# A change to a kernel

A Trainium2 kernel in Tile. Each change is traced through the code before it is run; then its result is given, and at the end why.

## The inputs

From the reference program:

~~~python
kernel_name = 'mk_seq_preln_d1_jaxref_r4_43890f'
_drawn_inputs = setup_inputs
def setup_inputs(seed: int=0):
    np.random.seed(seed)
    _w = jnp.asarray
    def _L0_attn_setup():
        import jax, jax.numpy as jnp
        import numpy as np
        HEADS = 32
        key = jax.random.key(seed)
        ks = jax.random.split(key, 5)
        H = 1024
        B, S = (2, 512)
        w_scale = 1.0 / np.sqrt(H)
        return {'x': jax.random.normal(ks[0], (B, S, H), dtype=jnp.float32), 'attn_qkvw': jax.random.normal(ks[1], (H, 3 * H), dtype=jnp.float32) * w_scale, 'attn_qkvb': jax.random.normal(ks[2], (3 * H,), dtype=jnp.float32) * 0.02, 'attn_ow': jax.random.normal(ks[3], (H, H), dtype=jnp.float32) * w_scale, 'attn_ob': jax.random.normal(ks[4], (H,), dtype=jnp.float32) * 0.02}
    _L0_attn_in = _L0_attn_setup()
    def _L0_ffn_setup():
        import jax, jax.numpy as jnp
        import numpy as np
        D = 1024
        F = 2752
        B, S = (4, 512)
        key = jax.random.key(seed)
        k_x, k_g, k_u, k_d = jax.random.split(key, 4)
        scale = 0.02
        return {'x': jax.random.normal(k_x, (B, S, D), dtype=jnp.float32), 'W_gate': jax.random.normal(k_g, (F, D), dtype=jnp.float32) * scale, 'W_up': jax.random.normal(k_u, (F, D), dtype=jnp.float32) * scale, 'W_down': jax.random.normal(k_d, (D, F), dtype=jnp.float32) * scale}
    _L0_ffn_in = _L0_ffn_setup()
    _d = {'L0_attn_x': _L0_attn_in['x'], 'L0_attn_attn_qkvw': _L0_attn_in['attn_qkvw'], 'L0_attn_attn_qkvb': _L0_attn_in['attn_qkvb'], 'L0_attn_attn_ow': _L0_attn_in['attn_ow'], 'L0_attn_attn_ob': _L0_attn_in['attn_ob'], 'L0_ffn_W_gate': _L0_ffn_in['W_gate'], 'L0_ffn_W_up': _L0_ffn_in['W_up'], 'L0_ffn_W_down': _L0_ffn_in['W_down']}
    _x0 = _d['L0_attn_x']
    _d['L0_attn_x'] = jax.random.normal(jax.random.fold_in(jax.random.key(seed), 1), (2, 1024, 1024), dtype=_x0.dtype)
    del _x0
    return _d
def setup_inputs(seed=0):
    import zlib
    import numpy as np
    out = dict(_drawn_inputs(seed))
    spreads = {}
    factors = {'L0_attn_attn_qkvb': 2.756, 'L0_attn_attn_ob': 2.815}
    for name, (base, spread) in spreads.items():
        noise = np.random.default_rng([zlib.crc32(name.encode()), seed]).standard_normal(out[name].shape)
        drawn = base * np.exp(spread * noise) if base else spread * noise
        out[name] = jnp.asarray(drawn.astype(out[name].dtype))
    for name, factor in factors.items():
        out[name] = (out[name] * factor).astype(out[name].dtype)
    return out
~~~

## The kernel

This version passes the check below. Lines that stand in the diff are not repeated here, as marked.

~~~python
import math
from contextlib import ExitStack
import concourse.bass as bass
import concourse.tile as tile
from concourse import mybir
from concourse._compat import with_exitstack
from concourse.masks import make_identity
F32 = mybir.dt.float32
F32R = mybir.dt.float32r
AF = mybir.ActivationFunctionType
ALU = mybir.AluOpType
AX = mybir.AxisListType
P = 128
HEADS = 32
HD = 32
NH = 512
EPS = 1e-5
PART = 4
DRAM = bass.MemoryType.DRAM
class Steps:
    def __init__(self):
# ... lines 22 to 49 stand in the diff
    tc: tile.TileContext,
    x: bass.AP,
    w_qk: bass.AP,
    w_v: bass.AP,
    b_qk: bass.AP,
    b_v: bass.AP,
    w_o: bass.AP,
    b_o: bass.AP,
    w_gu: bass.AP,
    w_gu_tail: bass.AP,
    w_dn: bass.AP,
    out: bass.AP,
):
    nc = tc.nc
    B, S, H = x.shape
    G = w_qk.shape[0]
# ... lines 66 to 71 stand in the diff
    FT = F - NFULL * P
    assert 2 * FT == P
# ... lines 74 to 80 stand in the diff
    dram = ctx.enter_context(tc.tile_pool(name="dram", bufs=1, space=DRAM))
    psum = ctx.enter_context(tc.tile_pool(name="psum", bufs=1, space=bass.MemoryType.PSUM))
    def ltile(shape, tag, bufs, name, dt=F32):
        return lin.tile(shape, dt, tag=tag, bufs=bufs, name=name)
    def T(name):
# ... lines 86 to 97 stand in the diff
        return const.tile(shape, F32, tag=tag, bufs=bufs, name=name)
    ident = const.tile([P, P], F32, tag="ident", name="ident")
    make_identity(nc, ident)
# ... lines 101 to 128 stand in the diff
        sd = small([P, 1], "sd", 3, f"sd_{name}")
# ... lines 130 to 151 stand in the diff
            nc.sync.dma_start(tiles[t], x[b, t * P : (t + 1) * P, :])
        def norm(t):
# ... lines 154 to 176 stand in the diff
            ps = st[w, s]
            nc.tensor.matmul(
                ps, wqk[b, g][:, w, kc, :], xnT[b, s][:, kc, :], start=(kc == 0), stop=(kc == KC - 1)
            )
            if kc < KC - 1:
                return
            bias = bqk_t[:, w * G + g : w * G + g + 1]
            full = Sm(f"qf_{b}_{g}_{w}_{s}")
            if w == 0:
                nc.vector.tensor_scalar(full, ps, bias, SCALE, ALU.add, ALU.mult)
            else:
                nc.scalar.activation(full, ps, AF.Identity, bias=bias, scale=1.0)
            hi = Sm(f"hi_{b}_{g}_{w}_{s}", F32R)
# ... lines 190 to 199 stand in the diff
                    last = w == 1 and s == NS - 1 and kc == KC - 1
# ... lines 201 to 221 stand in the diff
            nc.tensor.matmul(
                st["ps"],
                xnT[b, t // TB][:, kc, (t % TB) * P : (t % TB + 1) * P],
                st["w"][kc // 4][:, kc % 4, :],
                start=(kc == 0),
                stop=(kc == KC - 1),
            )
            if kc < KC - 1:
# ... lines 230 to 246 stand in the diff
            nc.gpsimd.memset(t[:, kt, :, 1, :], 1.0)
# ... lines 248 to 286 stand in the diff
                nc.tensor.matmul(
                    ps[:, s * NH : (s + 1) * NH],
                    self.q[i][:, qt * P : (qt + 1) * P],
                    self.k[i][:, s * NH : (s + 1) * NH],
                    start=True,
                    stop=True,
                )
            c = i * NT + qt
            nc.vector.tensor_reduce(self.nm[:, c : c + 1], ps, AX.X, ALU.max, negate=True)
        def spread(self):
# ... lines 297 to 309 stand in the diff
                nc.tensor.matmul(
                    ps[:, s * NH : (s + 1) * NH],
                    self.k[i][:, kt * P : (kt + 1) * P],
                    self.q[i][:, s * NH : (s + 1) * NH],
# ... lines 314 to 361 stand in the diff
            nxt = pairs[k + 1] if k + 1 < len(pairs) else None
            rows = []
# ... lines 364 to 478 stand in the diff
            if kc == 0:
                st["ps", which] = lps(f"pg_{b}_{blk}_{c}_{which}")
            ps = st["ps", which]
            nc.tensor.matmul(
                ps, w[:, which, kc, :], st["xT"][:, kc, :], start=(kc == 0), stop=(kc == KC - 1)
            )
            if kc < KC - 1:
                return
            if which == 0:
                sg = Sm(f"sg_{b}_{blk}_{c}")
                if tail:
                    nc.scalar.activation(sg[FT:], ps[:FT], AF.Silu)
# ... lines 491 to 516 stand in the diff
            if ci == 0:
                st["pd"] = lps(f"pd_{b}_{blk}_{pi}_{hf}_{t}")
            r = slice(FT, P) if c == NFULL else slice(0, P)
# ... lines 520 to 539 stand in the diff
        for c in chunks:
            if c % PART == 0:
                q.add(lambda pi=c // PART: alloc_h(pi))
# ... lines 543 to 602 stand in the diff
    from concourse.bass_utils import run_bass_kernel_spmd
    x = np.ascontiguousarray(inputs["L0_attn_x"])
    qkvw = np.asarray(inputs["L0_attn_attn_qkvw"])
    qkvb = np.asarray(inputs["L0_attn_attn_qkvb"])
    ow = np.asarray(inputs["L0_attn_attn_ow"])
    ob = np.ascontiguousarray(inputs["L0_attn_attn_ob"])
    wg = np.asarray(inputs["L0_ffn_W_gate"])
    wu = np.asarray(inputs["L0_ffn_W_up"])
    wd = np.asarray(inputs["L0_ffn_W_down"])
    H = x.shape[-1]
    F = wg.shape[0]
    G = KC = H // P
    NF = F // P
    gu = np.stack([wg, wu])
    arrays = {
        "in_x": x,
        "in_w_qk": np.ascontiguousarray(
            qkvw[:, : 2 * H].reshape(KC, P, 2, G, P).transpose(3, 1, 2, 0, 4)
        ),
        "in_w_v": np.ascontiguousarray(
            qkvw[:, 2 * H :].reshape(KC, P, H).transpose(1, 0, 2)
        ),
        "in_b_qk": np.ascontiguousarray(qkvb[: 2 * H].reshape(2 * G, P).T),
        "in_b_v": np.ascontiguousarray(qkvb[2 * H :]),
        "in_w_o": np.ascontiguousarray(ow.reshape(KC, P, H).transpose(1, 0, 2)),
        "in_b_o": ob,
        "in_w_gu": np.ascontiguousarray(
            gu[:, : NF * P].reshape(2, NF, P, KC, P).transpose(1, 4, 0, 3, 2)
        ),
        "in_w_gu_tail": np.ascontiguousarray(
            gu[:, NF * P :].reshape(2, F - NF * P, KC, P).transpose(3, 2, 0, 1)
        ).reshape(P, KC, 2 * (F - NF * P)),
        "in_w_dn": np.ascontiguousarray(wd.T),
    }
    nc = bacc.Bacc("TRN2", target_bir_lowering=False, num_devices=1, dynamic_dma_scratch_size=1024)
    args = [
        nc.dram_tensor(name, a.shape, mybir.dt.from_np(a.dtype), kind="ExternalInput").ap()
        for name, a in arrays.items()
    ]
    args.append(nc.dram_tensor("out_0", x.shape, F32, kind="ExternalOutput").ap())
    with tile.TileContext(nc) as tc:
        preln_block_kernel(tc, *args)
    r = run_bass_kernel_spmd(nc, [arrays], core_ids=[0])
    return r.results[0]["out_0"]
~~~

## The check

Each version is built for the chip and then run in the instruction-level simulator with its race detector on. The run must end, and the outputs must be finite and agree with the reference within bounds. A version can fail by a data race, a semaphore race, a deadlock, NaN or inf, wrong values, a read of memory that it has not written, or a refusal by the build. The simulator fills memory that was never written with NaN and refuses most reads of bytes that still belong to an earlier tile. Tile gives a tile its slot at its first write; tiles of one tag take their slots in the order in which the code first writes them, while other ready work may be reordered; a deadlock over slots is found when the kernel is built. The race detector takes semaphore waits and drains, with what follows from them, as order. Queue order serves between TensorE's matmuls and transposes, except in the row-tile case below; on another engine it does not order a compute instruction's write after an earlier compute instruction's read, whatever the distance. It also counts as data races, when nothing orders them, two engines on one PSUM bank and 32-partition quadrant, reads included; two matmuls from different row tiles of one tiling mode into one bank and quadrant; and two Pool instructions in which different Q7 cores both read or both write the same 16 partitions, the cores being counted from each operand's start partition. A wait on an engine's compute instruction covers its earlier compute instructions. Most reads of SBUF or PSUM bytes last written under another tensor's name are refused, padding included.

## Change 1, to the kernel above

~~~diff
--- before.py
+++ after.py
@@ -22,28 +22,59 @@
         self.items = []
     def add(self, fn, cost=0.0, needs=None, gives=None):
         self.items.append((fn, cost, needs, gives))
+    def slack(self, cost):
+        self.items.append((lambda: None, cost, None, None))
     @property
     def cost(self):
         return sum(i[1] for i in self.items)
-def interleave(done, *queues):
-    at = [0] * len(queues)
-    spent = [0.0] * len(queues)
-    total = [max(q.cost, 1e-9) for q in queues]
-    while True:
-        left = [i for i, q in enumerate(queues) if at[i] < len(q.items)]
-        if not left:
-            return
-        for i in sorted(left, key=lambda i: spent[i] / total[i]):
-            fn, cost, needs, gives = queues[i].items[at[i]]
-            if needs is None or needs in done:
-                fn()
-                at[i] += 1
-                spent[i] += cost
-                if gives is not None:
-                    done.add(gives)
-                break
-        else:
-            raise RuntimeError("the steps wait for each other")
+class Emitter:
+    def __init__(self):
+        self.done = set()
+        self.clock = 0.0
+        self.put_off = []
+    def later(self, delay, fn, gives=None):
+        self.put_off.append((self.clock + delay, len(self.put_off), fn, gives))
+    def settle(self, everything=False):
+        while True:
+            due = [p for p in self.put_off if p is not None and (everything or p[0] <= self.clock)]
+            if not due:
+                return
+            first = min(due, key=lambda p: p[:2])
+            self.put_off[self.put_off.index(first)] = None
+            first[2]()
+            if first[3] is not None:
+                self.done.add(first[3])
+    def run(self, *queues, side=()):
+        spent = {id(q): 0.0 for q in (*side, *queues)}
+        total = {id(q): max(q.cost, 1e-9) for q in (*side, *queues)}
+        while any(q.items for q in queues):
+            left = [q for q in (*side, *queues) if q.items]
+            for q in sorted(left, key=lambda q: spent[id(q)] / total[id(q)]):
+                fn, cost, needs, gives = q.items[0]
+                if needs is None or needs in self.done:
+                    q.items.pop(0)
+                    fn()
+                    spent[id(q)] += cost
+                    self.clock += cost
+                    if gives is not None:
+                        self.done.add(gives)
+                    self.settle()
+                    break
+            else:
+                waiting = [p for p in self.put_off if p is not None]
+                assert waiting, ("the steps wait for each other", [q.items[0][2] for q in left])
+                self.clock = min(p[0] for p in waiting)
+                self.settle()
+class Stream:
+    def __init__(self, bufs):
+        self.bufs, self.loads, self.at = bufs, [], 0
+    def next(self):
+        if self.at < len(self.loads):
+            self.at += 1
+            self.loads[self.at - 1]()
+    def begin(self):
+        for _ in range(self.bufs):
+            self.next()
 @with_exitstack
 def preln_block_kernel(
     ctx: ExitStack,
@@ -66,6 +97,7 @@
     KC = H // P
     NT = S // P
     NS = S // NH
+    NHF = H // NH
     TB = NH // P
     NFULL = w_gu.shape[0]
     F = w_dn.shape[0]
@@ -74,7 +106,8 @@
     HPG = P // HD
     PAIRS = HEADS // 2
     SCALE = 1.0 / math.sqrt(HD)
-    MM4, MM1 = 853.0, 213.0
+    MM4, MM1 = 855.0, 230.0
+    QTR = 4
     const = ctx.enter_context(tc.tile_pool(name="const", bufs=1))
     lin = ctx.enter_context(tc.tile_pool(name="lin", bufs=1))
     att = ctx.enter_context(tc.tile_pool(name="att", bufs=1))
@@ -86,12 +119,16 @@
         return ltile([P, KC, NH], "T", 2, name)
     def D(name):
         return ltile([P, 4, NH], "D", 3, name)
+    def Hs(name):
+        return ltile([P, 4, NH], "H", 2, name)
     def W(name):
         return ltile([P, 2, KC, P], "W", 2, name)
     def X(name):
         return ltile([P, H], "X", 6, name)
     def Sm(name, dt=F32):
         return ltile([P, NH], "S" if dt == F32 else "Sr", 3, name, dt)
+    def Pt(name):
+        return att.tile([P, S], F32, tag="p", bufs=8, name=name)
     def lps(name, shape=(P, NH)):
         return psum.tile(list(shape), F32, tag="lin", bufs=2, name=name)
     def small(shape, tag, bufs, name):
@@ -101,28 +138,24 @@
     eps_t = const.tile([P, 1], F32, tag="eps", name="eps_t")
     nc.vector.memset(eps_t, EPS)
     bqk_t = const.tile([P, 2 * G], F32, tag="bqk", name="bqk_t")
-    nc.sync.dma_start(bqk_t, b_qk)
-    bo_t = const.tile([P, H], F32, tag="bo", name="bo_t")
-    nc.sync.dma_start(bo_t, b_o.partition_broadcast(P))
+    def dtile(shape, name):
+        return dram.tile(shape, F32, tag=name, name=name)
     dq = {
-        (b, g, w, hl): dram.tile([P, S], F32, tag=f"dq{b}_{g}_{w}_{hl}", name=f"dq{b}_{g}_{w}_{hl}")
+        (b, g, w): dtile([2, P, S], f"dq{b}_{g}_{w}")
         for b in range(B)
         for g in range(G)
         for w in range(2)
-        for hl in range(2)
     }
-    dv = {
-        (b, hf): dram.tile([S, NH], F32, tag=f"dv{b}_{hf}", name=f"dv{b}_{hf}")
-        for b in range(B)
-        for hf in range(H // NH)
-    }
-    dctx = [dram.tile([H, S], F32, tag=f"dctx{b}", name=f"dctx{b}") for b in range(B)]
-    dsum = [dram.tile([HEADS, S], F32, tag=f"dsum{b}", name=f"dsum{b}") for b in range(B)]
-    drec = [dram.tile([HEADS, S], F32, tag=f"drec{b}", name=f"drec{b}") for b in range(B)]
-    done = set()
-    def layernorm(src, dst, name):
-        st = small([P, H // NH, nc.vector.BN_STATS_DIM], "st", 3, f"st_{name}")
-        for i in range(H // NH):
+    dv = {(b, hf): dtile([S, NH], f"dv{b}_{hf}") for b in range(B) for hf in range(NHF)}
+    dctx = {(b, i): dtile([H // QTR, S], f"dctx{b}_{i}") for b in range(B) for i in range(QTR)}
+    dsum = {(b, i): dtile([HEADS // QTR, S], f"dsum{b}_{i}") for b in range(B) for i in range(QTR)}
+    drec = {(b, i): dtile([HEADS // QTR, S], f"drec{b}_{i}") for b in range(B) for i in range(QTR)}
+    em = Emitter()
+    wst = Stream(2)
+    dst = Stream(3)
+    def layernorm(src, dst_, name):
+        st = small([P, NHF, nc.vector.BN_STATS_DIM], "st", 3, f"st_{name}")
+        for i in range(NHF):
             nc.vector.bn_stats(st[:, i, :], src[:, i * NH : (i + 1) * NH])
         mv = small([P, nc.vector.BN_AGGR_DIM], "mv", 3, f"mv_{name}")
         nc.vector.bn_aggr(mv, st.rearrange("p a b -> p (a b)"))
@@ -130,22 +163,22 @@
         nc.scalar.activation(sd, mv[:, 1:2], AF.Sqrt, bias=eps_t, scale=1.0)
         rstd = small([P, 1], "rstd", 3, f"rstd_{name}")
         nc.vector.reciprocal(rstd, sd)
-        nc.vector.tensor_scalar(dst, src, mv[:, 0:1], rstd, ALU.subtract, ALU.mult)
+        nc.vector.tensor_scalar(dst_, src, mv[:, 0:1], rstd, ALU.subtract, ALU.mult)
     def transpose_steps(q, dstT, src, t, name):
         def go(hf):
             pt = lps(f"pt_{name}_{hf}", (P, 4, P))
             for i in range(4):
                 kc = hf * 4 + i
                 nc.tensor.transpose(pt[:, i, :], src()[:, kc * P : (kc + 1) * P], ident)
-            dst = dstT()[:, hf * 4 : hf * 4 + 4, t * P : (t + 1) * P]
+            d = dstT()[:, hf * 4 : hf * 4 + 4, t * P : (t + 1) * P]
             if hf % 2 == 0:
-                nc.vector.tensor_copy(dst, pt)
+                nc.vector.tensor_copy(d, pt)
             else:
-                nc.scalar.copy(dst, pt)
+                nc.scalar.copy(d, pt)
         for hf in range(KC // 4):
-            q.add(lambda hf=hf: go(hf), 600.0)
+            q.add(lambda hf=hf: go(hf), 860.0)
     xnT = {}
-    def ln1_steps(q, b):
+    def ln1(b):
         tiles = {}
         def load(t):
             tiles[t] = X(f"x_{b}_{t}")
@@ -154,23 +187,23 @@
             layernorm(tiles[t], tiles[t], f"a{b}_{t}")
         def alloc(s):
             xnT[b, s] = T(f"xnT_{b}_{s}")
-        for t in range(NT + 3):
-            if t < NT:
-                q.add(lambda t=t: load(t))
-            if 0 <= t - 2 < NT:
-                q.add(lambda t=t - 2: norm(t))
-            if 0 <= t - 3 < NT:
-                u = t - 3
-                if u % TB == 0:
-                    q.add(lambda s=u // TB: alloc(s))
-                transpose_steps(
-                    q, lambda s=u // TB: xnT[b, s], lambda u=u: tiles[u], u % TB, f"a{b}_{u}"
-                )
+        def turn(q, u):
+            if u % TB == 0:
+                q.add(lambda: alloc(u // TB))
+            transpose_steps(
+                q, lambda: xnT[b, u // TB], lambda: tiles[u], u % TB, f"a{b}_{u}"
+            )
+        return load, norm, turn
     wqk = {}
-    def load_wqk(b, g):
-        wqk[b, g] = W(f"wqk_{b}_{g}")
-        nc.sync.dma_start(wqk[b, g], w_qk[g])
-    def qk_steps(q, b, g, load_next):
+    def plan_wqk(b, g):
+        def load():
+            wqk[b, g] = W(f"wqk_{b}_{g}")
+            nc.sync.dma_start(wqk[b, g], w_qk[g])
+        wst.loads.append(load)
+    def qk_steps(q, b, g):
+        plan_wqk(b, g)
+        def store(w, s, hl, part):
+            nc.sync.dma_start(dq[b, g, w][hl, :, s * NH : (s + 1) * NH], part.bitcast(F32))
         def project(w, s, kc, st={}):
             if kc == 0:
                 st[w, s] = lps(f"pq_{b}_{g}_{w}_{s}")
@@ -190,10 +223,11 @@
             nc.gpsimd.tensor_copy(hi, full)
             lo = Sm(f"lo_{b}_{g}_{w}_{s}", F32R)
             nc.gpsimd.tensor_tensor(lo, full, hi.bitcast(F32), ALU.subtract)
-            for hl, part in ((0, hi), (1, lo)):
-                nc.sync.dma_start(
-                    dq[b, g, w, hl][:, s * NH : (s + 1) * NH], part.bitcast(F32)
-                )
+            last = w == 1 and s == NS - 1
+            em.later(4000.0, lambda: store(w, s, 0, hi))
+            em.later(5500.0, lambda: store(w, s, 1, lo), ("qk", b, g) if last else None)
+            if last:
+                wst.next()
         for w in range(2):
             for s in range(NS):
                 for kc in range(KC):
@@ -201,21 +235,21 @@
                     q.add(
                         lambda w=w, s=s, kc=kc: project(w, s, kc),
                         MM4,
-                        gives=("qk", b, g) if last else None,
+                        gives=("proj", b, g) if last else None,
                     )
-        if load_next is not None:
-            q.add(load_next)
     def v_steps(q, b, hf):
-        st = {}
-        def load():
-            cols = slice(hf * NH, (hf + 1) * NH)
-            st["w"] = []
-            for i in range(KC // 4):
-                w = D(f"wv_{b}_{hf}_{i}")
-                nc.sync.dma_start(w, w_v[:, 4 * i : 4 * i + 4, cols])
-                st["w"].append(w)
-            st["b"] = Sm(f"bv_{b}_{hf}")
+        st = {"w": {}}
+        cols = slice(hf * NH, (hf + 1) * NH)
+        def load_w(i):
+            st["w"][i] = D(f"wv_{b}_{hf}_{i}")
+            nc.sync.dma_start(st["w"][i], w_v[:, 4 * i : 4 * i + 4, cols])
+        for i in range(KC // 4):
+            dst.loads.append(lambda i=i: load_w(i))
+        def load_b():
+            st["b"] = small([P, NH], "bv", 1, f"bv_{b}_{hf}")
             nc.sync.dma_start(st["b"], b_v[cols].partition_broadcast(P))
+        def store(t, vv):
+            nc.sync.dma_start(dv[b, hf][t * P : (t + 1) * P, :], vv)
         def project(t, kc):
             if kc == 0:
                 st["ps"] = lps(f"pvv_{b}_{hf}_{t}")
@@ -230,17 +264,17 @@
                 return
             vv = Sm(f"vv_{b}_{hf}_{t}")
             nc.vector.tensor_tensor(vv, st["ps"], st["b"], ALU.add)
-            nc.sync.dma_start(dv[b, hf][t * P : (t + 1) * P, :], vv)
-        q.add(load)
+            last = t == NT - 1
+            em.later(3000.0, lambda: store(t, vv), ("v", b, hf) if last else None)
+            if last:
+                for _ in range(KC // 4):
+                    dst.next()
+        q.add(load_b)
         for t in range(NT):
             for kc in range(KC):
-                last = t == NT - 1 and kc == KC - 1
-                q.add(
-                    lambda t=t, kc=kc: project(t, kc), MM4, gives=("v", b, hf) if last else None
-                )
-    vt = {}
+                q.add(lambda t=t, kc=kc: project(t, kc), MM4)
     vones = [
-        const.tile([P, NT, HPG, 2, HD], F32, tag=f"vones{i}", name=f"vones{i}") for i in range(2)
+        const.tile([P, NT, 2, 2, HD], F32, tag=f"vones{i}", name=f"vones{i}") for i in range(2)
     ]
     for t in vones:
         for kt in range(NT):
@@ -248,39 +282,31 @@
     class Pair:
         def __init__(self, b, n):
             self.b, self.n, self.g = b, n, (2 * n) // HPG
-            self.hf = self.g // (G // 2)
+            self.hf = self.g // (G // NHF)
             self.name = f"{b}_{n}"
-        def load(self):
-            b, g = self.b, self.g
-            self.q, self.k = [], []
+            self.v = vones[(b * PAIRS + n) % 2]
+            self.q, self.k, self.m, self.p = [], [], [None, None], {}
+        def load(self, i):
+            r = ((2 * self.n + i) % HPG) * HD
+            for w, tag, to in ((0, "qs", self.q), (1, "ks", self.k)):
+                t = att.tile([P, S], F32R, tag=tag, bufs=4, name=f"{tag}_{self.name}_{i}")
+                src = dq[self.b, self.g, w][0, r : r + HD, :]
+                parts = [[P * S, 2], [0, 2]] if w == 0 else [[0, 2], [P * S, 2]]
+                nc.sync.dma_start(
+                    t.bitcast(F32),
+                    bass.AP(src.tensor, src.offset, [[S, HD], *parts, [1, S]]),
+                )
+                to.append(t)
+        def load_v(self):
             for i in range(2):
-                r = ((2 * self.n + i) % HPG) * HD
-                for w, order, tag, to in ((0, (0, 0, 1, 1), "qs", self.q), (1, (0, 1, 0, 1), "ks", self.k)):
-                    t = att.tile([P, S], F32R, tag=tag, bufs=4, name=f"{tag}_{self.name}_{i}")
-                    for blk, hl in enumerate(order):
-                        nc.sync.dma_start(
-                            t[blk * HD : (blk + 1) * HD, :].bitcast(F32),
-                            dq[b, g, w, hl][r : r + HD, :],
-                        )
-                    to.append(t)
-        def load_v(self):
-            b, g = self.b, self.g
-            if (b, g) in vt:
-                return
-            t = vones[(b * G + g) % 2]
-            c = (g % (G // 2)) * P
-            for j in range(HPG):
+                c = ((2 * self.n + i) * HD) % NH
                 nc.sync.dma_start(
-                    t[:, :, j, 0, :],
-                    dv[b, self.hf][:, c + j * HD : c + (j + 1) * HD].rearrange(
-                        "(c p) n -> p c n", p=P
-                    ),
+                    self.v[:, :, i, 0, :],
+                    dv[self.b, self.hf][:, c : c + HD].rearrange("(c p) n -> p c n", p=P),
                 )
-            vt[b, g] = t
         def start(self):
             self.nm = small([P, HD], "nm", 2, f"nm_{self.name}")
             nc.gpsimd.memset(self.nm, 0.0)
-            self.p = {}
         def rows(self, i, qt):
             ps = psum.tile([P, S], F32, tag="s", bufs=2, name=f"s_{self.name}_{i}_{qt}")
             for s in range(NS):
@@ -297,13 +323,15 @@
             nmT = small([P, HD], "nmT", 2, f"nmT_{self.name}")
             nc.vector.transpose(nmT, self.nm)
             dm = dram.tile([HD, P], F32, tag="dm", bufs=3, name=f"dm_{self.name}")
-            nc.sync.dma_start(dm.rearrange("i (a c) -> a i c", c=HD), nmT)
-            self.m = []
-            for i in range(2):
-                m = att.tile([P, S], F32, tag="m", bufs=4, name=f"m_{self.name}_{i}")
+            def store():
+                nc.sync.dma_start(dm.rearrange("i (a c) -> a i c", c=HD), nmT)
+            def load(i):
+                self.m[i] = att.tile([P, S], F32, tag="m", bufs=4, name=f"m_{self.name}_{i}")
                 src = dm[i * NT : (i + 1) * NT, :].rearrange("i c -> (i c)")
-                nc.sync.dma_start(m, src.partition_broadcast(P))
-                self.m.append(m)
+                nc.sync.dma_start(self.m[i], src.partition_broadcast(P))
+            em.later(3000.0, store)
+            em.later(6500.0, lambda: load(0))
+            em.later(6600.0, lambda: load(1), ("max", self.b, self.n))
         def columns(self, i, kt):
             ps = psum.tile([P, S], F32, tag="s", bufs=2, name=f"t_{self.name}_{i}_{kt}")
             for s in range(NS):
@@ -314,48 +342,49 @@
                     start=True,
                     stop=True,
                 )
-            p = att.tile([P, S], F32, tag="p", bufs=5, name=f"p_{self.name}_{i}_{kt}")
+            p = Pt(f"p_{self.name}_{i}_{kt}")
             nc.vector.tensor_tensor(p, ps, self.m[i], ALU.add)
             nc.scalar.activation(p, p, AF.Exp)
             self.p[i, kt] = p
-        def values(self, kt, s):
-            if kt == 0 and s == 0:
+        def values(self, kt):
+            if kt == 0:
                 self.acc = psum.tile([P, NS, NH], F32, tag="acc", bufs=1, name=f"acc_{self.name}")
-            v = vt[self.b, self.g]
-            for i in range(2):
-                j = (2 * self.n + i) % HPG
-                lhsT = v[:, kt, j, :, :].rearrange("p a n -> p (a n)")
-                nc.tensor.matmul(
-                    self.acc[i * 2 * HD : (i + 1) * 2 * HD, s, :],
-                    lhsT,
-                    self.p[i, kt][:, s * NH : (s + 1) * NH],
-                    start=(kt == 0),
-                    stop=(kt == NT - 1),
-                )
+            for s in range(NS):
+                for i in range(2):
+                    nc.tensor.matmul(
+                        self.acc[i * 2 * HD : (i + 1) * 2 * HD, s, :],
+                        self.v[:, kt, i, :, :].rearrange("p a n -> p (a n)"),
+                        self.p[i, kt][:, s * NH : (s + 1) * NH],
+                        start=(kt == 0),
+                        stop=(kt == NT - 1),
+                    )
         def finish(self):
             cs = att.tile([P, S], F32, tag="cs", bufs=1, name=f"cs_{self.name}")
             nc.scalar.copy(cs, self.acc.rearrange("p a b -> p (a b)"))
-            for i in range(2):
-                h, r = 2 * self.n + i, 2 * i * HD
-                nc.sync.dma_start(dctx[self.b][h * HD : (h + 1) * HD, :], cs[r : r + HD, :])
-                nc.sync.dma_start(dsum[self.b][h : h + 1, :], cs[r + HD : r + HD + 1, :])
+            part, n = divmod(self.n, PAIRS // QTR)
+            def store(i):
+                h, r = 2 * n + i, 2 * i * HD
+                nc.sync.dma_start(dctx[self.b, part][h * HD : (h + 1) * HD, :], cs[r : r + HD, :])
+                nc.sync.dma_start(dsum[self.b, part][h : h + 1, :], cs[r + HD : r + HD + 1, :])
+            em.later(2500.0, lambda: store(0))
+            em.later(2600.0, lambda: store(1), ("ctx", self.b, self.n))
     def attention_steps():
         pairs = [Pair(b, n) for b in range(B) for n in range(PAIRS)]
         queues = []
+        RUN = 2
+        def prep(q, p):
+            q.add(lambda: p.load(0), needs=("qk", p.b, p.g))
+            q.add(lambda: p.load(1))
+            q.add(p.start)
         def row_steps(p):
-            out_ = []
-            for i in range(2):
-                for qt in range(NT):
-                    out_.append((lambda i=i, qt=qt: p.rows(i, qt), 2 * MM1))
-            return out_
-        def prep(q, p):
-            q.add(p.load, needs=("qk", p.b, p.g))
-            q.add(p.start)
+            return [(i, qt) for i in range(2) for qt in range(NT)]
         first = Steps()
         prep(first, pairs[0])
-        for fn, cost in row_steps(pairs[0]):
-            first.add(fn, cost)
+        first.add(pairs[0].load_v, needs=("v", 0, 0))
+        for i, qt in row_steps(pairs[0]):
+            first.add(lambda i=i, qt=qt: pairs[0].rows(i, qt), 2 * MM1)
         first.add(pairs[0].spread)
+        first.slack(9000.0)
         queues.append(first)
         for k, p in enumerate(pairs):
             q = Steps()
@@ -364,115 +393,163 @@
             if nxt is not None:
                 prep(q, nxt)
                 rows = row_steps(nxt)
-            q.add(p.load_v, needs=("v", p.b, p.hf))
             cols = [(kt, i) for kt in range(NT) for i in range(2)]
-            vals = []
+            ready, spread = [], False
             for c, (kt, i) in enumerate(cols):
+                if c == 4 and nxt is not None:
+                    q.add(nxt.load_v, needs=("v", nxt.b, nxt.hf))
                 for _ in range(2 if c > 1 else 0):
                     if rows:
-                        fn, cost = rows.pop(0)
-                        q.add(fn, cost)
+                        j, qt = rows.pop(0)
+                        q.add(lambda p=nxt, j=j, qt=qt: p.rows(j, qt), 2 * MM1)
                         if not rows:
-                            q.add(nxt.spread)
-                q.add(lambda p=p, i=i, kt=kt: p.columns(i, kt), 2 * MM1)
-                if c >= 3:
-                    vkt, vs = divmod(c - 3, 2)
-                    q.add(lambda p=p, a=vkt, s=vs: p.values(a, s), 2 * MM4 / 2)
-            for c in range(len(cols) - 3, len(cols)):
-                vkt, vs = divmod(c, 2)
-                q.add(lambda p=p, a=vkt, s=vs: p.values(a, s), 2 * MM4 / 2)
-            q.add(p.finish, gives=("ctx", p.b, p.n))
+                            spread = True
+                q.add(
+                    lambda p=p, i=i, kt=kt: p.columns(i, kt),
+                    2 * MM1,
+                    needs=("max", p.b, p.n) if c == 0 else None,
+                )
+                if spread and c >= 10:
+                    q.add(nxt.spread)
+                    spread = False
+                if i == 1:
+                    ready.append(kt)
+                if i == 0 and len(ready) == RUN:
+                    for v in ready:
+                        q.add(lambda p=p, v=v: p.values(v), 2 * MM4)
+                    ready = []
+            q.slack(1500.0)
+            for v in ready:
+                q.add(lambda p=p, v=v: p.values(v), 2 * MM4)
+            q.add(p.finish)
             queues.append(q)
         return queues
-    def recip_steps(q, b):
-        def go():
-            cols = HEADS * S // P
-            sm = small([P, cols], "sums", 1, f"sums_{b}")
+    ctxT = {}
+    def prep_ctx(b):
+        q = Steps()
+        def recip(i):
+            cols = HEADS // QTR * S // P
+            sm = small([P, cols], "sums", 2, f"sums_{b}_{i}")
             flat = lambda d: d.rearrange("h s -> (h s)").rearrange("(p c) -> p c", p=P)
-            nc.sync.dma_start(sm, flat(dsum[b]))
-            rc = small([P, cols], "recs", 1, f"recs_{b}")
-            nc.vector.reciprocal(rc, sm)
-            nc.sync.dma_start(flat(drec[b]), rc)
-        q.add(go, needs=("ctx", b, PAIRS - 1))
-    def oproj_steps(q, b, blk, st):
-        c0 = blk * NH
-        def load():
-            st["c"] = T(f"ctx_{b}_{blk}")
-            nc.sync.dma_start(
-                st["c"], dctx[b][:, c0 : c0 + NH].rearrange("(g p) n -> p g n", p=P)
-            )
-            for i in range(2):
-                r = D(f"rec_{b}_{blk}_{i}")
-                for j in range(HPG):
-                    src = drec[b][:, c0 : c0 + NH].rearrange("(g j) n -> j g n", j=HPG)
-                    nc.sync.dma_start(
-                        r[j * HD : (j + 1) * HD, :, :],
-                        src[j, i * 4 : i * 4 + 4, :].partition_broadcast(HD),
-                    )
-                part = st["c"][:, i * 4 : i * 4 + 4, :]
-                nc.gpsimd.tensor_tensor(part, part, r, ALU.mult)
+            nc.sync.dma_start(sm, flat(dsum[b, i]))
+            rc = small([P, cols], "recs", 2, f"recs_{b}_{i}")
+            def go():
+                nc.vector.reciprocal(rc, sm)
+                nc.sync.dma_start(flat(drec[b, i]), rc)
+            em.later(4000.0, go, ("rec", b, i))
+        def alloc(blk):
+            ctxT[b, blk] = T(f"ctx_{b}_{blk}")
+        def load(blk, i):
+            cols = slice(blk * NH, (blk + 1) * NH)
+            n = KC // QTR
+            part = ctxT[b, blk][:, i * n : (i + 1) * n, :]
+            nc.sync.dma_start(part, dctx[b, i][:, cols].rearrange("(g p) n -> p g n", p=P))
+            rec = Pt(f"rec_{b}_{blk}_{i}").rearrange("p (g n) -> p g n", g=n)
+            for j in range(HPG):
+                src = drec[b, i][:, cols].rearrange("(g j) n -> j g n", j=HPG)
+                nc.sync.dma_start(
+                    rec[j * HD : (j + 1) * HD, :, :], src[j].partition_broadcast(HD)
+                )
+            nc.gpsimd.tensor_tensor(part, part, rec, ALU.mult)
+        per = PAIRS // QTR
+        for i in range(QTR):
+            q.add(lambda i=i: recip(i), needs=("ctx", b, (i + 1) * per - 1))
+            for blk in range(NS):
+                if blk == 1 and i < QTR - 1:
+                    continue
+                if blk == 0:
+                    if i == 0:
+                        q.add(lambda: alloc(0), needs=("T", b, 0))
+                    q.add(lambda i=i: load(0, i), needs=("rec", b, i), gives=("prep", b, 0, i))
+                else:
+                    q.add(lambda: alloc(1), needs=("T", b, 1))
+                    for ii in range(QTR):
+                        q.add(lambda ii=ii: load(1, ii), gives=("prep", b, 1, ii))
+        return q
+    def oproj_steps(q, b, blk, st, xtile):
+        st["w"] = {}
+        def load_w(hf, i):
+            st["w"][hf, i] = D(f"wo_{b}_{blk}_{hf}_{i}")
+            nc.sync.dma_start(st["w"][hf, i], w_o[:, 4 * i : 4 * i + 4, hf * NH : (hf + 1) * NH])
+        for hf in range(NHF):
+            for i in range(KC // 4):
+                dst.loads.append(lambda hf=hf, i=i: load_w(hf, i))
+        def load_b(hf):
+            st["bo", hf] = Sm(f"bo_{b}_{blk}_{hf}")
+            nc.sync.dma_start(st["bo", hf], b_o[hf * NH : (hf + 1) * NH].partition_broadcast(P))
         def load_x(t):
             u = blk * TB + t
-            st["x", t] = X(f"x1_{b}_{u}")
+            st["x", t] = xtile(f"x1_{b}_{u}")
             nc.sync.dma_start(st["x", t], x[b, u * P : (u + 1) * P, :])
-            nc.gpsimd.tensor_tensor(st["x", t], st["x", t], bo_t, ALU.add)
-        def load_w(hf):
-            st["w"] = []
-            for i in range(KC // 4):
-                w = D(f"wo_{b}_{blk}_{hf}_{i}")
-                nc.sync.dma_start(w, w_o[:, 4 * i : 4 * i + 4, hf * NH : (hf + 1) * NH])
-                st["w"].append(w)
+            for hf in range(NHF):
+                xs = st["x", t][:, hf * NH : (hf + 1) * NH]
+                nc.gpsimd.tensor_tensor(xs, xs, st["bo", hf], ALU.add)
         def project(hf, t, g):
             if g == 0:
                 st["ps"] = lps(f"po_{b}_{blk}_{hf}_{t}")
             nc.tensor.matmul(
                 st["ps"],
-                st["c"][:, g, t * P : (t + 1) * P],
-                st["w"][g // 4][:, g % 4, :],
+                ctxT[b, blk][:, g, t * P : (t + 1) * P],
+                st["w"][hf, g // 4][:, g % 4, :],
                 start=(g == 0),
                 stop=(g == G - 1),
             )
             if g == G - 1:
                 xs = st["x", t][:, hf * NH : (hf + 1) * NH]
                 nc.vector.tensor_tensor(xs, st["ps"], xs, ALU.add)
-        def norm(t):
-            st["n", t] = X(f"xn2_{b}_{blk}_{t}")
-            layernorm(st["x", t], st["n", t], f"f{b}_{blk}_{t}")
+                if t == TB - 1:
+                    for _ in range(KC // 4):
+                        dst.next()
+        for hf in range(NHF):
+            q.add(lambda hf=hf: load_b(hf))
+        for t in range(TB):
+            q.add(lambda t=t: load_x(t))
+        q.slack(6000.0)
+        n = KC // QTR
+        for hf in range(NHF):
+            for t in range(TB):
+                for g in range(G):
+                    needs = ("prep", b, blk, g // n) if hf == 0 and t == 0 and g % n == 0 else None
+                    q.add(lambda hf=hf, t=t, g=g: project(hf, t, g), MM4, needs=needs)
+                if hf == NHF - 1:
+                    q.add(lambda t=t: norm2(b, blk, t, st))
+        q.add(lambda: None, gives=("oproj", b, blk))
+    def norm2(b, blk, t, st):
+        st["n", t] = X(f"xn2_{b}_{blk}_{t}")
+        layernorm(st["x", t], st["n", t], f"f{b}_{blk}_{t}")
+    def turn_steps(q, b, blk, st):
         def alloc():
             st["xT"] = T(f"xn2T_{b}_{blk}")
-        q.add(load)
+        q.add(alloc, gives=("T", b + 1, 0) if blk == NS - 1 else None)
         for t in range(TB):
-            q.add(lambda t=t: load_x(t))
-        for hf in range(H // NH):
-            q.add(lambda hf=hf: load_w(hf))
-            for t in range(TB):
-                for g in range(G):
-                    q.add(lambda hf=hf, t=t, g=g: project(hf, t, g), MM4)
-                if hf == 1 and t > 0:
-                    if t == 1:
-                        q.add(alloc)
-                    q.add(lambda t=t - 1: norm(t))
-                    if t > 1:
-                        transpose_steps(
-                            q, lambda: st["xT"], lambda t=t - 2: st["n", t], t - 2, f"f{b}_{blk}_{t - 2}"
-                        )
-        transpose_steps(
-            q, lambda: st["xT"], lambda: st["n", TB - 2], TB - 2, f"f{b}_{blk}_{TB - 2}"
-        )
-        q.add(lambda: norm(TB - 1))
-        transpose_steps(
-            q, lambda: st["xT"], lambda: st["n", TB - 1], TB - 1, f"f{b}_{blk}_{TB - 1}"
-        )
+            transpose_steps(q, lambda: st["xT"], lambda t=t: st["n", t], t, f"f{b}_{blk}_{t}")
     chunks = list(range(NFULL + 1))
     parts = [chunks[i : i + PART] for i in range(0, len(chunks), PART)]
-    def load_gu(st, b, blk, c):
-        w = W(f"gu_{b}_{blk}_{c}")
-        if c < NFULL:
-            nc.sync.dma_start(w, w_gu[c])
-        else:
-            nc.sync.dma_start(w[:, 0, :, :], w_gu_tail)
-        st["gu", c] = w
     def ffn_steps(q, b, blk, st):
+        def load_gu(c):
+            w = W(f"gu_{b}_{blk}_{c}")
+            if c < NFULL:
+                nc.sync.dma_start(w, w_gu[c])
+            else:
+                nc.sync.dma_start(w[:, 0, :, :], w_gu_tail)
+            st["gu", c] = w
+        def load_d(pi, hf):
+            part = parts[pi]
+            w = D(f"wd_{b}_{blk}_{pi}_{hf}")
+            r0 = part[0] * P
+            cols = slice(hf * NH, (hf + 1) * NH)
+            nf = min(len(part), NFULL - part[0])
+            nc.sync.dma_start(
+                w[:, :nf, :], w_dn[r0 : r0 + nf * P, cols].rearrange("(c p) n -> p c n", p=P)
+            )
+            if nf < len(part):
+                nc.sync.dma_start(w[FT:, nf, :], w_dn[r0 + nf * P : F, cols])
+            st["wd", pi, hf] = w
+        for c in chunks:
+            wst.loads.append(lambda c=c: load_gu(c))
+        for pi in range(len(parts)):
+            for hf in range(NHF):
+                dst.loads.append(lambda pi=pi, hf=hf: load_d(pi, hf))
         def gate_up(c, which, kc):
             tail = c == NFULL
             w = st["gu", c]
@@ -491,26 +568,18 @@
                 else:
                     nc.scalar.activation(sg, ps, AF.Silu)
                 st["sg"] = sg
+            h = st["h", c // PART]
             if which == 1:
-                h = st["h", c // PART]
                 nc.vector.tensor_tensor(h[:, c % PART, :], ps, st["sg"], ALU.mult)
+                wst.next()
             elif tail:
-                h = st["h", c // PART]
                 nc.vector.tensor_tensor(h[FT:, c % PART, :], ps[FT:], st["sg"][FT:], ALU.mult)
+                wst.next()
         def alloc_h(pi):
-            st["h", pi] = ltile([P, PART, NH], "H", 2, f"h_{b}_{blk}_{pi}")
-        def load_d(pi, hf):
-            part = parts[pi]
-            w = D(f"wd_{b}_{blk}_{pi}_{hf}")
-            r0 = part[0] * P
-            cols = slice(hf * NH, (hf + 1) * NH)
-            nf = min(len(part), NFULL - part[0])
-            nc.sync.dma_start(
-                w[:, :nf, :], w_dn[r0 : r0 + nf * P, cols].rearrange("(c p) n -> p c n", p=P)
-            )
-            if nf < len(part):
-                nc.sync.dma_start(w[FT:, nf, :], w_dn[r0 + nf * P : F, cols])
-            st["wd", hf] = w
+            st["h", pi] = Hs(f"h_{b}_{blk}_{pi}")
+        def store(t):
+            u = blk * TB + t
+            nc.sync.dma_start(out[b, u * P : (u + 1) * P, :], st["x", t])
         def down(pi, hf, t, ci):
             part = parts[pi]
             c = part[ci]
@@ -520,20 +589,19 @@
             nc.tensor.matmul(
                 st["pd"],
                 st["h", pi][r, ci, t * P : (t + 1) * P],
-                st["wd", hf][r, ci, :],
+                st["wd", pi, hf][r, ci, :],
                 start=(ci == 0),
                 stop=(ci == len(part) - 1),
             )
             if ci == len(part) - 1:
                 xs = st["x", t][:, hf * NH : (hf + 1) * NH]
                 nc.vector.tensor_tensor(xs, st["pd"], xs, ALU.add)
-                if pi == len(parts) - 1 and hf == 1:
-                    u = blk * TB + t
-                    nc.sync.dma_start(out[b, u * P : (u + 1) * P, :], st["x", t])
+                if pi == len(parts) - 1 and hf == NHF - 1:
+                    em.later(1500.0, lambda: store(t))
+                if t == TB - 1:
+                    dst.next()
         def down_steps(pi):
-            for hf in range(H // NH):
-                q.add(lambda hf=hf: load_d(pi, hf))
-            for hf in range(H // NH):
+            for hf in range(NHF):
                 for t in range(TB):
                     for ci in range(len(parts[pi])):
                         q.add(lambda hf=hf, t=t, ci=ci: down(pi, hf, t, ci), MM4)
@@ -543,60 +611,86 @@
             for which in range(2 if c < NFULL else 1):
                 for kc in range(KC):
                     q.add(lambda c=c, w=which, kc=kc: gate_up(c, w, kc), MM4)
-            if c + 2 in chunks:
-                q.add(lambda c=c + 2: load_gu(st, b, blk, c))
             if c % PART == 0 and c > 0:
                 down_steps(c // PART - 1)
+            if c == NFULL and blk == NS - 1:
+                q.add(lambda: None, gives=("T", b + 1, 1))
+        q.slack(4000.0)
         down_steps(len(parts) - 1)
-    def tail_steps(q, b):
-        recip_steps(q, b)
-        for blk in range(NS):
-            st = {}
-            q.add(lambda st=st, blk=blk: (load_gu(st, b, blk, 0), load_gu(st, b, blk, 1)))
-            oproj_steps(q, b, blk, st)
-            ffn_steps(q, b, blk, st)
+    def joined(qs):
+        out_ = Steps()
+        for k in qs:
+            out_.items.extend(k.items)
+        return out_
     with tc.manual_schedule():
-        head = Steps()
-        head.add(lambda: load_wqk(0, 0))
-        ln1_steps(head, 0)
-        head.add(lambda: load_wqk(0, 1))
-        qk_steps(head, 0, 0, None)
-        interleave(done, head)
-        fill = Steps()
-        def group_steps(b, gs):
-            for g in gs:
-                if (b, g) == (0, 0):
-                    continue
-                nb, ng = (b, g + 1) if g + 1 < G else (b + 1, 0)
-                nxt = (lambda nb=nb, ng=ng: load_wqk(nb, ng)) if nb < B else None
-                qk_steps(fill, b, g, nxt)
+        head, fill, keep_qk = Steps(), Steps(), Steps()
+        load, norm, turn = ln1(0)
+        for t in range(4):
+            head.add(lambda t=t: load(t))
+        head.add(lambda: (nc.sync.dma_start(bqk_t, b_qk), wst.begin()))
+        for t in range(NT):
+            if t == 0:
+                head.add(lambda: norm(0))
+            if t + 1 < NT:
+                head.add(lambda t=t + 1: norm(t))
+            turn(head, t)
+            if t + 4 < NT:
+                head.add(lambda t=t + 4: load(t))
+        head.add(dst.begin)
+        qk_steps(head, 0, 0)
         v_steps(fill, 0, 0)
-        group_steps(0, range(0, G // 2))
+        for g in range(1, G // 2):
+            qk_steps(fill, 0, g)
         v_steps(fill, 0, 1)
-        group_steps(0, range(G // 2, G))
-        ln1_steps(fill, 1)
+        load1, norm1, turn1 = ln1(1)
+        for g in range(G // 2, G):
+            qk_steps(fill, 0, g)
+            if g == G - 2:
+                for t in range(4):
+                    fill.add(lambda t=t: load1(t))
+        for t in range(NT):
+            if t == 0:
+                fill.add(lambda: norm1(0))
+                fill.add(lambda: norm1(1))
+                fill.slack(5000.0)
+            if t + 2 < NT:
+                fill.add(lambda t=t + 2: norm1(t))
+            turn1(fill, t)
+            if t + 4 < NT:
+                fill.add(lambda t=t + 4: load1(t))
         v_steps(fill, 1, 0)
-        group_steps(1, range(0, G // 2))
+        for g in range(0, G // 2):
+            qk_steps(fill, 1, g)
         v_steps(fill, 1, 1)
-        group_steps(1, range(G // 2, G))
+        for g in range(G // 2, G):
+            qk_steps(fill if g < G - 1 else keep_qk, 1, g)
+        keep_qk.add(lambda: None, gives=("T", 0, 0))
+        keep_qk.add(lambda: None, gives=("T", 0, 1))
+        def tail(q, b, both):
+            sts = [{} for _ in range(NS)]
+            if both:
+                oproj_steps(q, b, 0, sts[0], X)
+                oproj_steps(q, b, 1, sts[1], Pt)
+            for blk in range(NS):
+                if not both:
+                    oproj_steps(q, b, blk, sts[blk], X)
+                    q.slack(6000.0)
+                turn_steps(q, b, blk, sts[blk])
+                q.slack(1500.0)
+                ffn_steps(q, b, blk, sts[blk])
+        ffn0, ffn1, keep = Steps(), Steps(), Steps()
+        tail(ffn0, 0, False)
+        while keep.cost < 30 * MM4:
+            keep.items.insert(0, ffn0.items.pop())
+        tail(ffn1, 1, False)
         queues = attention_steps()
-        def joined(qs):
-            out_ = Steps()
-            for k in qs:
-                out_.items.extend(k.items)
-            return out_
-        interleave(done, joined(queues[: PAIRS + 2]), fill)
-        ffn0 = Steps()
-        tail_steps(ffn0, 0)
-        keep = Steps()
-        spare = 30 * MM4
-        while keep.cost < spare:
-            keep.items.insert(0, ffn0.items.pop())
-        interleave(done, joined(queues[PAIRS + 2 :]), ffn0)
-        ffn1 = Steps()
-        tail_steps(ffn1, 1)
-        interleave(done, keep)
-        interleave(done, ffn1)
+        em.run(head)
+        em.run(joined(queues[: PAIRS + 1]), fill)
+        prep0, prep1 = prep_ctx(0), prep_ctx(1)
+        em.run(joined(queues[PAIRS + 1 :]), joined([keep_qk, ffn0]), side=(prep0, prep1))
+        em.run(keep, side=(prep1,))
+        em.run(ffn1, side=(prep1,))
+        em.settle(True)
 def kernel(**inputs):
     import numpy as np
     import concourse.bacc as bacc
~~~

### Trace

1. The diff in order.
 - `interleave` becomes `Emitter` (a clock, with put-off calls) and `Stream` (loads ahead).
 - `p` (5 to 8) and `bv` tiles change; `bo_t` goes.
 - `dq` becomes `[2, P, S]`; `dctx`, `dsum` and `drec` are split in four.
 - LN1 is driven by hand through tag `X`.
 - The qk and v stores are put off; tags `S` and `Sr`, 3 slots each.
 - `vones` is per pair; q/k loads use one DMA; `m` loads are put off; `values` covers both halves.
 - `prep_ctx` is a side queue with tag `T` and `rec` tiles in tag `p`.
 - `oproj_steps`, `norm2` and `turn_steps` replace the combined steps; tags `X`, `T`, `D`.
 - FFN loads go through streams; the out stores are put off; the driver is rewritten.

2. Put-off stores against slots. `hi` and `lo` of one projection take two of the three `Sr` slots. The stores fall due 4000 and 5500 after the projection. The next projection ends 8 × 855 = 6840 of its own cost later, and other queues only add to the clock. So both stores are emitted before the next `hi` is written, and lo1 does not wait for an unemitted store. `vv` at 3000 closes the same way.

3. Streams. `dst.begin` loads v00 parts 0 and 1 and v01 part 0. At the last matmul of v00, two `next` calls take the two slots just read. Each oproj half frees two and loads two; each `(pi, hf)` of down frees one and loads one. Planning order equals use order: v00, v01, v10, v11, then wo, wd by block. `wst` holds two and advances after each group or chunk. No load is placed before the last reader of the slot it needs.

4. q/k load. The source walk is `[[S, HD], parts, [1, S]]`, so partition 4d+blk holds row d. For q, parts give hl 0,0,1,1; for k, 0,1,0,1. Both operands carry the same permutation, so the contraction over 128 partitions still sums the four hi/lo products. The destination is a plain 128-partition tile, 32·2·2·S elements on both sides. `("qk", b, g)` is given by the last put-off store, so DRAM is written before the read.

5. Pairs. `load_v` of the next pair comes at c == 4, into the `vones` tile of the previous pair, whose `values` are already emitted. Columns hold (0,0) to (2,0), five `p` tiles, before values 0 and 1 run; a `rec` tile makes six of 8. `m`, `qs` and `ks` need four slots each at most. At the first columns `needs=("max", ...)` waits for both `m` loads; an empty choice jumps the clock, so the assert is not met.

6. Space. lin: T 32, D 24, H 16, W 16, X 24, S and Sr 12 = 124 KiB. att: qs, ks and m 48, p 32, cs 4 = 84. vones 8, bv 2, small ones under 3. That is about 221 KiB, against 224 less a scratch that the build sets to 1 KiB. Against the passing version p adds 12 and bv 2, while vones drops 8, bo 4 and sums/recs 1: about +1 KiB. PSUM stays 4 + 2 + 2 banks.

7. Tag `T`. ctx_0_0 and ctx_0_1 follow the last projection of batch 1. xn2T_0_0 takes the slot of ctx_0_0. `("T", 1, 0)` is given when xn2T_0_1 is created; by then the FFN of block 0 and oproj of block 1 are emitted, so both slots can be released. `("T", 1, 1)` comes after the last gate_up, moved into `keep`; `prep1` is carried along there as a side queue. This closes.

8. Tag `X`, six slots. In LN1 load t+4 follows turn t, five live at most. In oproj, b = 0, blk = 0: four `x1` tiles are loaded, TB = 512/128 = 4. They stay live to the end of the FFN, since `down` adds into `st["x", t]` and `store` reads it. Two slots remain. For the second half the steps are:
 - t=0: 8 matmuls, add, `norm2(0)` writes n0 (slot 5).
 - t=1: `norm2(1)` writes n1 (slot 6).
 - t=2: `norm2(2)` calls `X(...)` and its `tensor_scalar` is the first write of n2.
 - t=3: the same for n3.
 Eight tiles are wanted. Who releases n0? Only the transposes in `turn_steps`, queued after the whole oproj, after `norm2(3)`. The old code placed the transposes of t−2 between norms, so n0 was read before n2.

9. Can those transposes run anyway while n2 waits? They are on TensorE and n2's write is on VectorE, so the order of each engine decides, under `tc.manual_schedule()`. VectorE in code order: add(2), n2's write (waits for n0), add(3), n3's write, the copy of pt half 0. TensorE: the matmuls of t=3 get a `lin` slot, because add(1) and add(2) are done. pt_0 half 0 takes the other. pt_0 half 1 needs a third, but po_3 waits for add(3) and pt half 0 for its copy, both behind n2's write on VectorE. The half-1 transposes read columns 512 to 1023 of n0, so n0 is not released. The circle is n2's write → n0's release → half-1 transposes → `lin` slot → add(3) → n2's write.

10. Could reordering break the circle? On VectorE it would have to move add(3) or a pt copy ahead of n2's write, inside a block named manual schedule. Even then n3 and the rest depend on the same liberty. The printed lines add no slot: `X` still has 6, and `Pt` for x1 is used only when `both` is true, while both calls pass False.

11. Weighing. Stores, streams, the permuted load and tag `T` close. Tag `X` wants eight live tiles from six slots in each block of both batches, whatever the data. The forecast is a slot deadlock found at build; the remaining doubt is the freedom to reorder in step 10.

Verdict before the run: it deadlocks (chance of passing: 10 in 100).

### Result

The version deadlocked.

~~~text
DeadlockException: Deadlock detected!
Tile nm_1_4_6784 (needed by I-6785, InstMemset from kernel.py::309) is waiting for a slot of tag 'nm' of pool 'const' (bufs=2); all of that tag's slots are held by nm_1_2_6045, nm_1_3_6445.
Tile xn2_0_0_2_6156 (needed by I-6166, InstTensorScalarPtr from kernel.py::166) is waiting for a slot of tag 'X' of pool 'lin' (bufs=6); all of that tag's slots are held by x1_0_0_5807, x1_0_1_5811, x1_0_2_5815, x1_0_3_5819, xn2_0_0_0_6055, xn2_0_0_1_6114.
Tile t_1_1_1_2_6193 (needed by I-6194, InstMatmult from kernel.py::338) is waiting for a slot of tag 's' of pool 'psum' (bufs=2); all of that tag's slots are held by s_1_2_0_6_6177, s_1_2_0_7_6183.
If the tiles on a line above must be live at the same time, raise bufs= for their tag or give some of them another tag.
  line 737, in kernel: with tile.TileContext(nc) as tc:
~~~

## Trying a fix

Step 8 found this: `xn2_0_0_2` waits on tag `X`, whose six slots hold `x1_0_0` to `x1_0_3`, `xn2_0_0_0` and `xn2_0_0_1`. The `nm` and `s` lines follow from VectorE stalled there. A repair must emit each transpose pair before the norm that reuses its slot.

~~~diff
--- before.py
+++ after.py
@@ -512,5 +512,5 @@
                     needs = ("prep", b, blk, g // n) if hf == 0 and t == 0 and g % n == 0 else None
                     q.add(lambda hf=hf, t=t, g=g: project(hf, t, g), MM4, needs=needs)
-                if hf == NHF - 1:
+                if hf == NHF - 1 and t < 2:
                     q.add(lambda t=t: norm2(b, blk, t, st))
         q.add(lambda: None, gives=("oproj", b, blk))
@@ -524,4 +524,6 @@
         for t in range(TB):
             transpose_steps(q, lambda: st["xT"], lambda t=t: st["n", t], t, f"f{b}_{blk}_{t}")
+            if t + 2 < TB:
+                q.add(lambda t=t + 2: norm2(b, blk, t, st))
     chunks = list(range(NFULL + 1))
     parts = [chunks[i : i + PART] for i in range(0, len(chunks), PART)]
~~~

Four `x1` tiles and two `xn2` tiles now fill tag `X` exactly. `norm2(2)` follows both transposes of n0, and `norm2(3)` those of n1, so each awaited release precedes its writer. At the next block one old `x1` may still await its store beside four new ones: five of six. No bytes are added. The doubt is a second fault, in the roughly 221 KiB of space or in the put-off steps, that the deadlock hid. Chance of passing: 77 in 100.

The patched version was refused by the build.

~~~text
ValueError: Unable to balance aps with more than 3 dims for APs qs_0_0_0_441 and dq0_0_0_77 with shapes [128, 1, 1, 1024] and [32, 2, 2, 1024]; aps [[1024, 128], [1, 1], [1, 1], [1, 1024]] and [[1024, 32], [131072, 2], [0, 2], [1, 1024]]
  Generated at kernel.py:295
  line 739, in kernel: with tile.TileContext(nc) as tc:
~~~

### A second try, on top of the first

The deadlock message is gone, and a build refusal that it likely hid shows instead; the first cause stands. The destination `qs_0_0_0_441` is [128, 1024]. The source of `dq0_0_0_77` has shape [32, 2, 2, 1024], steps 1024, 131072, 0 and 1. The repeat's step of 0 cannot merge with its neighbours, so matching the 128 partitions takes 32, 2 and 2, with 1024 behind: four dims, where three are allowed. Change 1 set this off by replacing the four block loads in `Pair.load` with one hand-built `bass.AP`; `ks` has the same four dims. A repair needs plain patterns and one row order for q and k. Four [32, 1024] loads per tile supply both: block `blk` holds hl 0, 0, 1, 1 for q and 0, 1, 0, 1 for k. The stacked `dq` stays.

~~~diff
--- before.py
+++ after.py
@@ -291,10 +291,10 @@
             for w, tag, to in ((0, "qs", self.q), (1, "ks", self.k)):
                 t = att.tile([P, S], F32R, tag=tag, bufs=4, name=f"{tag}_{self.name}_{i}")
-                src = dq[self.b, self.g, w][0, r : r + HD, :]
-                parts = [[P * S, 2], [0, 2]] if w == 0 else [[0, 2], [P * S, 2]]
-                nc.sync.dma_start(
-                    t.bitcast(F32),
-                    bass.AP(src.tensor, src.offset, [[S, HD], *parts, [1, S]]),
-                )
+                for blk in range(4):
+                    hl = blk // 2 if w == 0 else blk % 2
+                    nc.sync.dma_start(
+                        t[blk * HD : (blk + 1) * HD, :].bitcast(F32),
+                        dq[self.b, self.g, w][hl, r : r + HD, :],
+                    )
                 to.append(t)
         def load_v(self):
~~~

Source and destination of each load are now [32, 1024], two dims on either side, so nothing needs splitting. Row `blk * HD + d` means the same d in both operands, and the four blocks give the four hi/lo products. Every `("qk", b, g)` still precedes the reads. No slot or byte is added. The other printed loads need at most three dims after merging. What remains is the space total and a race or wrong value that neither earlier run reached. Chance of passing: 77 in 100.

The patched version passed the check.

The run confirms both patches together, in the simulator and not on a chip; the first alone was refused, and the second without the first was not run. They cure both faults. Given up are the single DMA per q or k tile and the last two norms' place inside `oproj_steps`. "A repair must emit each transpose pair before the norm that reuses its slot" is too strong: a separate tag with enough slots, where there is room for it, would also do. Transposes between the norms in `oproj_steps` are another place. The separate tag was not run. "A repair needs plain patterns" also says more than the refusal does, which names only the number of dims.

## Why change 1 failed

The deciding rule for the deadlock comes from the code and the message: under `tc.manual_schedule()` a write waiting for a slot holds back later work on its engine. The reader that frees the slot, or something that this reader needs, then stands behind the write. Before the change, transposes of t-2 between the norms protected these lines.

The second fault has its own rule, stated by the refusal: the build must balance both patterns of a DMA, and it balances at most three dims. Equal element counts are not enough. A step of 0 between two other steps stays a dim of its own, so the source pattern here has four dims. Before the change each block of 32 partitions had its own load, two dims on either side.

On a chip. The build stops while the instructions are being ordered, so no program exists and nothing reaches a chip.

The trace in hindsight. Step 8 decided the first result, and the message confirms its count.

Step 9 is incomplete: it closes the circle through a "`lin` slot" and leaves out the attention steps interleaved on TensorE. The message lists no `lin` wait; it shows tags `s` and `nm` waiting too. Whether the `lin` circle alone would close was not run. Step 10 left open whether reordering could break the circle; the result settles that doubt.

Step 4 checked the element count and the row order of the q/k load, but not its number of dims, so the "permuted load" that step 11 lists among the parts that close did not close: the build refused it. The values of that single permuted load stay not run. The patched version loads the blocks separately and passes, and its space total, about 221 KiB in step 6, is unchanged by the patches.

To carry over. When a change moves the readers that release a tile behind a whole loop of writers under a manual schedule, count the tag's live tiles at each first write. Then check whether the releasing reader comes earlier in code order. A later reader is still safe where neither it nor anything that it needs stands behind the waiting write; work of other queues interleaved on the same engines counts in that check. For a hand-built DMA pattern, count the dims that both sides need after matching, not only the elements.
